# A change to a kernel

A Trainium2 kernel in raw Bass. Each change is traced through the code before it is run; then its result is given, and at the end why.

## The inputs

From the reference program:

~~~python
kernel_name = 'mk_conv_preact_d2_conv_nchw192_cf5e6d'
~~~

The reference program's inputs, by name, type and shape:

~~~text
x: float32 [16, 192, 56, 56]
L0_conv_Wk: float32 [192, 192]
L0_conv_Wv: float32 [192, 192]
L0_conv_Wr: float32 [192, 192]
L0_conv_Wo: float32 [192, 192]
L0_conv_ln_g: float32 [192]
L0_conv_ln_b: float32 [192]
L0_conv_w_decay: float32 [192]
L0_conv_u: float32 [192]
L1_conv_g1: float32 [192]
L1_conv_b1: float32 [192]
L1_conv_g2: float32 [192]
L1_conv_b2: float32 [192]
L1_conv_W_in_x: float32 [384, 192]
L1_conv_W_in_z: float32 [384, 192]
L1_conv_conv_w_f: float32 [384, 4]
L1_conv_conv_b_f: float32 [384]
L1_conv_W_xproj_f: float32 [44, 384]
L1_conv_W_dt_f: float32 [384, 12]
L1_conv_dt_bias_f: float32 [384]
L1_conv_A_log_f: float32 [384, 16]
L1_conv_D_f: float32 [384]
L1_conv_conv_w_b: float32 [384, 4]
L1_conv_conv_b_b: float32 [384]
L1_conv_W_xproj_b: float32 [44, 384]
L1_conv_W_dt_b: float32 [384, 12]
L1_conv_dt_bias_b: float32 [384]
L1_conv_A_log_b: float32 [384, 16]
L1_conv_D_b: float32 [384]
L1_conv_W_out: float32 [192, 384]
L1_conv_b_out: float32 [192]
~~~

## The kernel

This version passes the check below. Parts that the changes do not touch are left out, as marked.

~~~python
from contextlib import ExitStack
import concourse.bass as bass
from concourse import mybir
F32 = mybir.dt.float32
ALU = mybir.AluOpType
ACT = mybir.ActivationFunctionType
B, C, L = 16, 192, 3136
CP, CJ = 96, 2
T, NC = 448, 7
EJ = 3
NS = 16
R = 12
CLAMP = 30.0
NI = 2 * NC
NP = NS // 2
PER = EJ * NP
Q = NI * PER
CHUNK = [(0, c) for c in range(NC)] + [(1, c) for c in reversed(range(NC))]
# ... lines 19 to 21 left out
NV = [0]
# ... lines 23 to 28 left out
class Waits:
    def __init__(self, e):
        self.e, self.at = e, {}
    def wait_ge(self, sem, value):
        if value > self.at.get(sem.num, 0):
            self.e.wait_ge(sem, value)
            self.at[sem.num] = value
def ch(c):
    return slice(c * T, (c + 1) * T)
def rev(ap, s):
    return ap[:, ::-1] if s else ap
def side_schedule():
    pe, act, dve, pool, sp = [], [], [], [], []
# ... lines 42 to 72 left out
    for i in range(NI):
# ... lines 74 to 90 left out
        else:
# ... lines 92 to 103 left out
            sp.append((o + 2.5, "out", i, 0))
            sp.append((t + PER + 4, "yl", i, 0))
        for e in range(EJ):
            t = NP * (EJ * i + e + 1) + LAG - 1
            if not s:
                act.append((t + 0.9, "ye", i, e))
            else:
                dve.append((t + 1.5, "ye", i, e))
# ... lines 112 to 124 stand in the diff
        jobs[name, i, e] = (k, b, used.get(b, 0))
        used[b] = used.get(b, 0) + 1
        if t < -10:
            first = dict(used)
    jobs["cv", 0, 0] = (None, DUBANK, 0)
    return plans, jobs, first
class Steps:
    def __init__(self, plan):
        self.plan, self.next = plan, 0
# ... lines 134 to 140 left out
def build(nc, d, ctx):
    def sb(name, shape, dt=F32):
        return ctx.enter_context(nc.sbuf_tensor(name, shape, dt))
    def sem(name):
        return ctx.enter_context(nc.semaphore(name))
    ident = sb("ident", [128, 128])
    grp = sb("grp", [CP, CP])
    ones = sb("ones", [128, 128])
    w0 = sb("w0", [CP, CJ, 3 * C])
# ... lines 150 to 152 left out
    outb = sb("outb", [CP, CJ])
# ... lines 154 to 158 left out
    wout = sb("wout", [128, EJ, C])
# ... lines 160 to 163 left out
    rep = sb("rep", [128, 128])
    diag = sb("diag", [128, EJ, 4, 128])
    skipd = sb("skipd", [128, 2, EJ, 128])
    zero = sb("zero", [128, EJ, 3])
    vece = [sb(f"vece{s}", [128, 4, EJ]) for s in range(2)]
    tap = sb("tap", [128, 2, EJ * 4])
    mv = sb("mv", [CP, CJ, 2])
    gs = sb("gs", [CP, 6, CJ])
# ... lines 172 to 181 stand in the diff
    dd = nc.dram_tensor("taps", (2, 128, EJ, 4, 128), F32, kind="Internal").ap()
    yd = nc.dram_tensor("y_forward", (NC, 128, EJ, T), F32, kind="Internal").ap()
    def x_of(x, b):
        return x[bass.ds(b, 1)].rearrange("o (j p) n -> p (o j) n", p=CP)
    loads = [
        (ident, d["c_ident"]), (grp, d["c_grp"]), (rep, d["c_rep"]), (ones, d["c_ones"]),
        (w0[:, :, 0:C], d["wk"]), (w0[:, :, C:2 * C], d["wv"]), (w0[:, :, 2 * C:3 * C], d["wr"]),
        (wo[0], d["wo0"]), (wo[1], d["wo1"]), (lnv, d["lnv"]), (wuv[:, :, 0:2], d["wuv"]), (bout, d["b_out"]),
        (wx, d["wx"]), (wz, d["wz"]), (vec1, d["vec1"]), (wout, d["wout"]),
    ]
    for s in range(2):
        loads += [(xpw[s], d[f"xpw{s}"]), (wdt[s], d[f"wdt{s}"]), (Am[s], d[f"alog{s}"]),
                  (vece[s][:, 0:3, :], d[f"vece{s}"]), (tap[:, s, :], d[f"tap{s}"])]
    s_w = sem("weights_loaded")
# ... lines 196 to 210 stand in the diff
                e.wait_ge(s_wg, k + 1)
                e.dma_start(dd[s], diag[:, :, :, :]).then_inc(s_wd, 16)
                e.wait_ge(s_wd, 16 * (k + 2))
        @blk.scalar
        def _(e):
            e.wait_ge(s_w, all_w)
            e.activation(wuv[:, :, 2], wuv[:, :, 0], ACT.Exp).then_inc(s_we, 1)
            for s in range(2):
# ... lines 219 to 224 stand in the diff
            e.wait_ge(s_we, 1)
            e.tensor_scalar(wuv[:, :, 2], wuv[:, :, 2], -1.0, None, ALU.mult, ALU.bypass).then_inc(s_wv, 1)
            e.wait_ge(s_wv, 1)
            e.tensor_tensor(wuv[:, :, 3], wuv[:, :, 2], wuv[:, :, 1], ALU.add).then_inc(s_wv, 1)
            e.wait_ge(s_wv, 2)
            e.tensor_scalar(wuv[:, :, 3], wuv[:, :, 3], 40.0, None, ALU.min, ALU.bypass).then_inc(s_wv, 1)
            e.wait_ge(s_we, 4)
            e.tensor_scalar(wuv[:, :, 3], wuv[:, :, 3], -1.0, None, ALU.add, ALU.bypass)
# ... lines 233 to 243 left out
            for s in range(2):
                e.tensor_scalar(Am[s][:, :, :], Am[s][:, :, :], -1.0, None, ALU.mult, ALU.bypass)
                e.tensor_scalar(vece[s][:, 3, :], vece[s][:, 0, :], CLAMP, None, ALU.add, ALU.bypass)
                for j in range(EJ):
                    e.tensor_scalar(skipd[:, s, j, :], ident[:, :], vece[s][:, 2, j:j + 1], None, ALU.mult, ALU.bypass)
            e.memset(zero[:, :, :], 0.0).then_inc(s_wz, 1)
            for s in (1, 0):
                if not s:
                    e.wait_ge(s_wd, 32)
                for j in range(EJ):
                    for k in range(4):
# ... lines 255 to 264 stand in the diff
            for o in range(CJ):
                e.matmul(ps[0:CP, 0, o:o + 1], wo[0][:, o * CP:(o + 1) * CP], lnv[:, 1, 0:1], start=True, stop=False)
                e.matmul(ps[0:CP, 0, o:o + 1], wo[1][0:64, o * CP:(o + 1) * CP], lnv[0:64, 1, 1:2], start=False,
                         stop=True).then_inc(s_wb, 1)
            for i, (wt, b) in enumerate(((wx, 1), (wz, 3))):
                for o in range(EJ):
                    for j in range(CJ):
# ... lines 272 to 303 stand in the diff
            at[0] += (phase - at[0]) % 4
        n = 1
        for s in shape:
            n *= s
        o = at[0]
        at[0] += n
        assert at[0] <= arena_n, at[0]
        v = arena[0:parts, o:o + n]
        if len(shape) == 2:
            v = v.rearrange("p (a b) -> p a b", a=shape[0])
        elif len(shape) == 3:
            v = v.rearrange("p (a b c) -> p a b c", a=shape[0], b=shape[1])
        return v
    NU = 3 * NC
    MID = NC // 2
    CLOSE = [(MID, MID)] + [(s, c) for s in range(MID + 1, NC) for c in (s, NC - 1 - s)]
# ... lines 320 to 326 left out
    Ot = take(6, T1 + 3, phase=1)[:, :, 0:T1]
    s1 = take(2, T1)
    bq = take(3, 2 * T1)
    kk = take(2, T, phase=0)
    dn = take(3, 2 * T, phase=0)
    rc = take(2, T, phase=2)
    tn = take(2, T, phase=2)
# ... lines 334 to 345 stand in the diff
    b_r, b_r1, b_r2, b_r3, b_rg = (sem("b_" + k) for k in ("recept", "rrelu", "rexp", "rln", "gate"))
    b_ha, b_h, b_mn, b_hc, b_sq, b_vr, b_rl, b_rs, b_hn, b_op, b_xo = (
        sem("b_" + k) for k in ("hadd", "h", "mean", "cent", "sq", "var", "rln2", "rsq", "hn", "out", "x"))
# ... lines 349 to 358 stand in the diff
    def seg(ap):
        return ap.rearrange("p (a b) -> p a b", a=2)[:, :, 1:T1]
    def both(ap):
        return ap.rearrange("p (a b) -> p a b", a=2)
    def late(n):
        s, c = CLOSE[n]
# ... lines 365 to 423 left out
    def layer0_vector(e):
        w = Waits(e)
        for k in range(3):
            e.memset(Ot[:, 2 * k, 0:1], -1e38).then_inc(b_in, 1)
# ... lines 428 to 445 stand in the diff
                if name == "h":
                    i = HDVE.index((n, k))
                    a, b, m, units = both_ways(n, k)
                    w.wait_ge(b_y, units)
                    w.wait_ge(b_rg, m + 1)
                    e.tensor_tensor(a, a, b, ALU.add).then_inc(b_hx, 1)
                    w.wait_ge(b_hx, i + 1)
                    e.tensor_tensor(a, a, sg[:, m, :], ALU.mult).then_inc(b_hv, 1)
# ... lines 454 to 458 left out
                if name == "hc":
                    w.wait_ge(b_mn, n + 1)
                    e.tensor_tensor(ha, ha, o, ALU.subtract).then_inc(b_hc, 1)
                    e.tensor_tensor(hm, hm, rev(o[late_rows, :], f), ALU.subtract).then_inc(b_hc, 1)
                if name == "hn":
                    w.wait_ge(b_rs, n + 1)
                    e.tensor_tensor(ha, ha, o, ALU.mult).then_inc(b_hn, 1)
                    e.tensor_tensor(hm, hm, rev(o[late_rows, :], f), ALU.mult).then_inc(b_hn, 1)
                if name == "xo":
                    x = x1[:, k, ch(c)]
                    w.wait_ge(b_op, nth(n, k) + 1)
                    e.scalar_tensor_tensor(x, half_out(n, k), outb[:, k:k + 1], x, ALU.add, ALU.add).then_inc(b_xo, 1)
                    w.wait_ge(b_xo, nth(n, k) + 1)
                    e.bn_stats(st[:, k, c, :], x).then_inc(b_ag, 1)
# ... lines 473 to 479 left out
        for U in range(ROUNDS):
            if U < NU:
# ... lines 482 to 487 left out
                e.tensor_tensor_scan(Ot[:, 2 * t + s % 2, 1:T1], wuv[:, h, 2:3].to_broadcast([128, T]),
                                     kk[:, U % 2, :], Ot[:, 2 * t + 1 - s % 2, T:T1] if s else -1e38, ALU.add,
                                     ALU.max).then_inc(b_o, 1)
            u = U - 2
            if 0 <= u < NU:
# ... lines 493 to 495 left out
                e.scalar_tensor_tensor(both(dn[:, u % 3, :]), seg(bq[:, u % 3, :]), wuv[:, u % 3 // 2, 3:4],
                                       seg(atile(u)), ALU.mult, ALU.add).then_inc(b_dn, 1)
            side(U - 0.5)
            u = U - 1
            if 0 <= u < NU:
                w.wait_ge(b_eb, u + 1)
                w.wait_ge(b_v, u + 1)
                w.wait_ge(b_bi, 1)
                e.scalar_tensor_tensor(bq[:, u % 3, T1 + 1:2 * T1], ps[:, VB, 0:T], bi[:, u % 3 // 2:u % 3 // 2 + 1],
                                       bq[:, u % 3, 1:T1], ALU.add, ALU.mult).then_inc(b_bv, 1)
            u = U - 3
            if 0 <= u < NU:
                t = tn[:, u % 2, :]
                w.wait_ge(b_tn, u + 1)
                e.scalar_tensor_tensor(t, t, 2.0, rc[:, u % 2, :], ALU.subtract, ALU.mult).then_inc(b_nw, 1)
            u = U - 1
            if 0 <= u < NU:
                w.wait_ge(b_ea, u + 1)
                w.wait_ge(b_bv, u + 1)
                w.wait_ge(b_ca, u - 2)
# ... lines 516 to 522 stand in the diff
        for _ in range(n):
# ... lines 524 to 554 stand in the diff
                if name == "mA":
                    w.wait_ge(b_rg, len(GATES))
# ... lines 557 to 560 left out
                    if s == MID + 2:
                        w.wait_ge(b_kv, NU)
                        w.wait_ge(b_bv, NU)
# ... lines 564 to 583 left out
                if name == "o":
                    for m in two:
# ... lines 586 to 599 left out
                        e.matmul(half_out(m, k), wo[0][:, k * CP:(k + 1) * CP], ys[:, 3 * CLOSE[m][1], :],
                                 start=True, stop=False)
                    for m in two:
# ... lines 603 to 635 stand in the diff
            e.activation(kk[:, u % 2, :], ps[:, KB, 0:T], ACT.Copy).then_inc(b_kv, 1)
        steps = Steps(plan0_act)
        def side(g):
            for name, n, k in steps.due(g):
                o = ps[:, JB[n % 2], 0:T] if name in ("r1", "r2") else stat(n)
                if name == "r1":
                    w.wait_ge(b_r, n + 1)
                    e.activation(o, o, ACT.Relu, bias=bi[:, 2 + GATES[n][0] // 2:3 + GATES[n][0] // 2]).then_inc(b_r1, 1)
                    w.wait_ge(b_r1, n + 1)
                    e.activation(o, o, ACT.Exp, scale=-1.0, bias=CLAMP).then_inc(b_r2, 1)
                if name == "r2":
                    w.wait_ge(b_r2, n + 1)
                    e.activation(o, o, ACT.Ln, bias=1.0).then_inc(b_r3, 1)
                    w.wait_ge(b_r3, n + 1)
                    e.activation(sg[:, n, :], o, ACT.Exp, scale=-1.0, bias=half[:, :]).then_inc(b_rg, 1)
                if name in ("sq", "rs"):
                    s, c = CLOSE[n]
                    rows, f = late(n)
                if name == "sq":
                    w.wait_ge(b_hc, 2 * n + 2)
                    w.wait_ge(b_vr, n - 1)
# ... lines 657 to 665 stand in the diff
                    w.wait_ge(b_rl, n + 1)
                    e.activation(rd[:, n - 3, :] if n > 2 else o, o, ACT.Exp, scale=-0.5).then_inc(b_rs, 1)
        copy(0)
        for U in range(ROUNDS):
# ... lines 670 to 672 left out
            if 0 <= u < NU:
                w.wait_ge(b_dn, u + 1)
                w.wait_ge(b_nw, u - 1)
                e.activation(rc[:, u % 2, :], dn[:, u % 3, 0:T], ACT.Ln).then_inc(b_ln, 1)
                w.wait_ge(b_ln, u + 1)
                e.activation(rc[:, u % 2, :], rc[:, u % 2, :], ACT.Exp, scale=-1.0).then_inc(b_iv, 1)
            side(U - 0.5)
            if U < NU:
                s, t = divmod(U, 3)
                if U + 3 < NU:
                    w.wait_ge(b_o, U + 1)
                    w.wait_ge(b_s1, U - 2)
                    e.activation(Ot[:, 2 * t + 1 - s % 2, 0:1], Ot[:, 2 * t + s % 2, T:T1], ACT.Copy).then_inc(b_ed, 1)
                w.wait_ge(b_s2, U + 1)
                b = bq[:, t, 1:T1]
                e.activation(b, b, ACT.Exp).then_inc(b_eb, 1)
                w.wait_ge(b_s1, U + 1)
                w.wait_ge(b_dn, U - 1)
                e.activation(both(atile(U)), s1[:, U % 2, :].unsqueeze(1).to_broadcast([128, 2, T1]), ACT.Exp,
                             bias=wuv[:, t // 2, 2:3]).then_inc(b_ea, 1)
# ... lines 693 to 718 left out
        for U in range(ROUNDS):
# ... lines 720 to 750 left out
    xc = take(NXC, T, phase=0)
# ... lines 752 to 762 left out
    gy = take(EJ, T)
    gz = take(EJ, T, phase=2)
    zs = take(T, phase=0)
    car = take(2 * EJ, NP)
    tmp = gz[0:CP, :, :]
    plans, jobs, first = side_schedule()
    plan_pe, plan_act, plan_dve, plan_pool, plan_sp = plans
# ... lines 770 to 776 stand in the diff
    c_t1, c_t2, c_t3, c_du, c_dp = (sem("c_" + k) for k in ("tabs", "texp", "tln", "du", "dups"))
    c_z1, c_z2, c_z3, c_z4, c_g = (sem("c_" + k) for k in ("zrel", "zexp", "zln", "zsig", "gate"))
    s_nw, s_xw, s_yw, s_cw, s_dg, s_out = (sem(k) for k in ("n_stored", "xp_stored", "y_stored", "bc_stored",
                                                            "taps_loaded", "x_stored"))
# ... lines 781 to 787 stand in the diff
        if (name, i, e) == ("cv", 0, 0):
            w.wait_ge(c_cd, 4)
            return
        w.wait_ge(c_wt, jobs[name, i, e][0] + 1)
    def bank_of(name, i, e=0):
        return jobs[name, i, e][1]
    def freed(w, name, i, e=0):
        _, b, k = jobs[name, i, e]
        w.wait_ge(c_wf[b], k + 1)
# ... lines 797 to 810 left out
    def product_done(w, q):
        if ON_VECTOR[q // NP % EJ][q % NP]:
            w.wait_ge(c_bv, NV[q + 1])
        else:
            w.wait_ge(c_bp, q + 1 - NV[q + 1])
    def y_free(w, r):
        w.wait_ge(c_ya, min(r, EJ * NC))
        w.wait_ge(c_yv, r - EJ * NC)
# ... lines 819 to 824 stand in the diff
        def job(name, i, k):
            _, b, n = jobs[name, i, k]
            w.wait_ge(c_wf[b], n)
            return ps[:, b, 0:T]
        def side(g):
            for name, i, k in steps.due(g):
                s, c = CHUNK[i]
                if name == "dp":
# ... lines 833 to 835 left out
                    w.wait_ge(c_bv, NV[NP * r])
# ... lines 837 to 839 left out
                if name == "n1":
                    w.wait_ge(c_ns, 2 * i + 2)
# ... lines 842 to 844 left out
                    m.then_inc(c_wt, 1)
                if name == "n2":
# ... lines 847 to 850 left out
                    m.then_inc(c_wt, 1)
# ... lines 852 to 858 left out
                if name == "cv":
# ... lines 860 to 870 left out
                    m.then_inc(c_wt, 1)
                if name == "xp":
# ... lines 873 to 877 left out
                    m.then_inc(c_wt, 1)
                if name == "t":
                    freed(w, "xp", i)
                    o = job(name, i, k)
                    e.matmul(o, wdt[s][:, k * 128:(k + 1) * 128], res[0:R + 1, :], start=True, stop=True).then_inc(c_wt, 1)
                if name == "z":
                    w.wait_ge(s_nl[i % 2], 16 * ((i - NC) // 2 + 1))
                    o = job(name, i, k)
                    for j in range(CJ):
# ... lines 887 to 895 stand in the diff
                    m.then_inc(c_wt, 1)
                if not i:
                    busy(e, *behind.get((name, k), (0, 0)))
        side(-10)
        for g in range(-2, Q + LAG):
            q = g - LAG
            if 0 <= q < Q:
# ... lines 903 to 911 left out
                if p % 2:
                    w.wait_ge(c_mc, q + 1)
                    for a in range(2):
                        for h in range(2):
# ... lines 916 to 918 left out
                            if a:
                                m.then_inc(c_sm, 1)
            side(g)
        side(Q + 200)
    def layer1_vector(e):
        w = Waits(e)
        w.wait_ge(n1.v, n1.vector(e, w, 0))
        e.tensor_scalar(nrm[:, 0, T:2 * T], x1[:, 1, ch(0)], gs[:, 4, 1:2], gs[:, 5, 1:2], ALU.mult,
                        ALU.add).then_inc(c_ns, 1)
        e.memset(xh[0][:, :, 0:3], 0.0).then_inc(c_pad, 1)
# ... lines 929 to 940 stand in the diff
                if name == "nc":
                    filled(w, "n1", i)
                    b = bank_of("n1", i)
                    o = nrm[:, i % 2, 0:T]
                    e.tensor_tensor(o, o, ps[0:CP, b, 0:T], ALU.subtract).then_inc(c_nc, 1)
                    o = nrm[:, i % 2, T:2 * T]
                    e.tensor_tensor(o, o, ps[0:CP, b, 0:T], ALU.subtract).then_inc(c_wf[b], 1)
                if name == "nq":
                    freed(w, "n1", i)
                    o = nrm[:, i % 2, T:2 * T]
                    e.tensor_tensor(tmp[:, 1, :], o, o, ALU.mult).then_inc(c_nq, 1)
                if name == "nm":
                    w.wait_ge(c_nr, i + 1)
                    for j in range(CJ):
                        o = nrm[:, i % 2, j * T:j * T + T]
                        e.tensor_tensor(o, o, tmp[:, 2, :], ALU.mult).then_inc(c_nm, 1)
                if name == "cd":
                    freed(w, "x", i, k)
                    o = ps[:, DUBANK, 0:T]
                    for q in range(4):
                        h, g = xh[0][:, k, q:q + T], tap[:, 0, 4 * k + q:4 * k + q + 1]
                        w.wait_ge(c_cd, q)
                        if not q:
                            e.tensor_scalar(o, h, g, None, ALU.mult, ALU.bypass).then_inc(c_cd, 1)
                        else:
                            e.scalar_tensor_tensor(o, h, g, o, ALU.mult, ALU.add).then_inc(c_cd, 1)
# ... lines 967 to 990 left out
        def product(q):
            r, i, k, p, s = pair(q)
            w.wait_ge(c_dp, r + 1)
            b_loaded(w, i, p)
            w.wait_ge(c_sc, q - NB + 1)
            e.tensor_tensor(two(bb[:, q % NB, :]), ps[:, DUBANK, 0:T].unsqueeze(1).to_broadcast([128, 2, T]),
                            br[:, p - 1:p + 1, :], ALU.mult).then_inc(c_bv, 1)
        def scan(q):
            r, i, k, p, s = pair(q)
            w.wait_ge(c_ex, 2 * q + 2)
            product_done(w, q)
            w.wait_ge(c_rs, q + 1)
            w.wait_ge(c_mc, q - NH + 1)
            w.wait_ge(c_ca, q - NH + 1)
            n = p - p % 2 + s
            e.tensor_tensor_scan(rev(hh[:, q % NH, 0:W2], s), rev(decays(q)[:, 0:W2], s), rev(bb[:, q % NB, 0:W2], s),
                                 car[:, 2 * k + p % 2, n:n + 1] if i % NC else 0.0, ALU.mult, ALU.add).then_inc(c_sc, 1)
        side(-10)
        for g in range(-AHEAD, Q):
            if g >= 0:
                scan(g)
            if g + AHEAD < Q and ON_VECTOR[(g + AHEAD) // NP % EJ][(g + AHEAD) % NP]:
                product(g + AHEAD)
            side(g)
        side(Q + 200)
    def layer1_scalar(e):
        e.preload_act_table_set("natural_log_exp_and_others")
# ... lines 1018 to 1027 stand in the diff
                        filled(w, "x", i - 2, EJ - 1)
                        w.wait_ge(s_nw, 16 * (i - 1))
                    for j in range(CJ if i else 1):
                        e.activation(nrm[:, i % 2, j * T:j * T + T], x1[:, j, ch(c)], ACT.Identity,
                                     scale=gs[:, 4, j:j + 1], bias=gs[:, 5, j:j + 1]).then_inc(c_ns, 1)
                if name == "nq":
                    freed(w, "n1", i)
                    w.wait_ge(c_nc, i + 1)
# ... lines 1036 to 1038 left out
                if name == "nr":
# ... lines 1040 to 1042 left out
                    e.activation(rs, ps[0:CP, b, 0:T], ACT.Ln, bias=eps[0:CP, :]).then_inc(c_wf[b], 1)
                    freed(w, "n2", i)
                    e.activation(rs, rs, ACT.Exp, scale=-0.5).then_inc(c_nr, 1)
# ... lines 1046 to 1050 left out
                if name == "xe":
# ... lines 1052 to 1056 left out
                    e.activation(xh[i % 2][:, k, 3:T + 3], ps[:, b, 0:T], ACT.Identity,
                                 bias=bxz[:, 0, k:k + 1]).then_inc(c_wf[b], 1)
                if name == "c1":
# ... lines 1060 to 1063 left out
                    e.activation(xc[:, r % NXC, :], ps[:, bank_of("cv", i, k), 0:T], ACT.Relu,
                                 bias=vece[s][:, 3, k:k + 1]).then_inc(c_c1, 1)
# ... lines 1066 to 1127 left out
        def decay(q):
# ... lines 1129 to 1134 left out
            for a in range(2):
                n = p - p % 2 + a
                e.activation(two(decays(q))[:, a, :], dt2[:, r % NR2, p % 2, :], ACT.Exp,
                             scale=Am[s][:, 2 * k + p % 2, n:n + 1]).then_inc(c_ex, 1)
# ... lines 1139 to 1162 left out
    def layer1_pool(e):
# ... lines 1164 to 1167 left out
        def side(g):
            for name, i, k in steps.due(g):
# ... lines 1170 to 1183 left out
                if name == "g":
                    freed(w, "z", i, k)
                    e.tensor_tensor(gz[:, k, :], gz[:, k, :], zs[:, :], ALU.mult).then_inc(c_g, 1)
        def product(q):
            r, i, k, p, s = pair(q)
            spread(w, s_du, r % NR2, r)
            b_loaded(w, i, p)
            w.wait_ge(c_sc, q - NB + 1)
            e.tensor_tensor(two(bb[:, q % NB, :]), du2[:, r % NR2, :].unsqueeze(1).to_broadcast([128, 2, T]),
                            br[:, p:p + 2, :], ALU.mult).then_inc(c_bp, 1)
        def output(q):
            r, i, k, p, s = pair(q)
            w.wait_ge(c_sc, q + 1)
            w.wait_ge(s_cl[p // 2], 32 * (i + 1))
            w.wait_ge(c_sm, q - NPR + 1)
            e.tensor_tensor(pr[:, q % NPR, :].rearrange("p (a b) -> p a b", a=2), two(hh[:, q % NH, :]),
                            cr[:, p - p % 2:p - p % 2 + 2, :], ALU.mult).then_inc(c_mc, 1)
        side(-10)
        for g in range(-AHEAD, Q + 1):
            if g >= 1:
                output(g - 1)
            if g + AHEAD < Q and not ON_VECTOR[(g + AHEAD) // NP % EJ][(g + AHEAD) % NP]:
                product(g + AHEAD)
            side(g)
        side(Q + 200)
    def layer1_sync(e, xnext, xout):
        w = Waits(e)
        for name, i, k in Steps(plan_sp).due(Q + 200):
            if name == "dg":
# ... lines 1213 to 1218 stand in the diff
                e.dma_start(nd[c], nrm[:, i % 2, :].rearrange("p (j t) -> p j t", j=CJ)).then_inc(s_nw, 16)
            if name == "nl":
                w.wait_ge(s_nw, 16 * NC)
                if i - 2 >= NC:
                    filled(w, "z", i - 2, EJ - 1)
                else:
                    filled(w, "x", i - 2, EJ - 1)
                e.dma_start(nrm[:, i % 2, :].rearrange("p (j t) -> p j t", j=CJ), nd[c]).then_inc(s_nl[i % 2], 16)
# ... lines 1227 to 1258 left out
            if name in ("dd", "de"):
# ... lines 1260 to 1262 left out
                w.wait_ge(c_ex, 2 * NP * (r - NR2 + 1))
# ... lines 1264 to 1266 left out
            if name == "ud":
                r = EJ * i + k
                w.wait_ge(c_du, r + 1)
                w.wait_ge(c_bp, NP * (r - NR2 + 1) - NV[NP * max(r - NR2 + 1, 0)])
# ... lines 1271 to 1273 left out
            if name == "ys":
                w.wait_ge(c_ya, EJ * (i + 1))
                e.dma_start(yd[i], gy[:, :, :]).then_inc(s_yw, 16)
            if name == "yl":
                w.wait_ge(s_yw, 16 * NC)
                if i > NC:
                    w.wait_ge(c_sm, PER * i)
                e.dma_start(yf[:, :, :], yd[c]).then_inc(s_yl[i % 2], 16)
# ... lines 1282 to 1291 stand in the diff
        with nc.Block() as blk:
            @blk.gpsimd
            def _(e):
                for q in sems1:
# ... lines 1296 to 1301 left out
        with nc.Block() as blk:
            @blk.sync
            def _(e):
                layer1_sync(e, xnext, xout)
            blk.gpsimd(layer1_pool)
            blk.scalar(layer1_scalar)
            blk.vector(layer1_vector)
            blk.tensor(layer1_tensor)
# ... lines 1310 to 1316 stand in the diff
    import concourse.bacc as bacc
    from concourse.bass_utils import run_bass_kernel_spmd
    v = {k: np.asarray(a) for k, a in inputs.items()}
# ... lines 1320 to 1344 left out
    for s, sfx in enumerate("fb"):
        w = wt(v[l1 + "W_xproj_" + sfx], 128)
        xp = np.zeros((128, EJ, 64), np.float32)
# ... lines 1348 to 1363 left out
~~~

## The check

Each version is built for the chip and then run in the instruction-level simulator with its race detector on. The run must end, and the outputs must be finite and agree with the reference within bounds. A version can fail by a data race, a semaphore race, a deadlock, NaN or inf, wrong values, a read of memory that it has not written, or a refusal by the build. The simulator fills memory that was never written with NaN and refuses most reads of bytes that still belong to an earlier tile.

## Change 1, to the kernel above

~~~diff
--- before.py
+++ after.py
@@ -112,13 +112,19 @@
         if not s:
             sp.append((t + 1.5, "ys", i, 0))
     sp += [(PER * (NC - 2) + 13, "dg", 1, 0), (PER * (NI - 2) + 13, "dg", 0, 0)]
-    dve += [(PER * (i + 2) + 12 if i < NI - 2 else Q + 5, "st", CHUNK[i][1], 0) for i in range(NC, NI - 1)]
+    sp.append((PER * NC, "pl", NI - 1, 0))
+    dve += [(PER * (i + 2) + 12 if i < NI - 2 else Q - 9, "st", CHUNK[i][1], 0) for i in range(NC, NI - 1)]
+    dve += [(Q - 20, "st", 0, 0), (Q - 8.5, "ga", 0, 0), (Q - 6.5, "gb", 0, 0), (Q - 4.5, "gc", 0, 0), (Q - 2.5, "gd", 0, 0),
+            (Q - 0.5, "gi", 0, 0)]
+    pe += [(Q - 7.5, "gm", 0, 0), (Q - 5.5, "gv", 0, 0), (Q - 1.5, "gw", 0, 0), (Q + 0.2, "oa", NI - 1, 0),
+           (Q + 0.3, "oa", NI - 1, 1), (Q + 0.4, "gk", 0, 0)]
+    act.append((Q - 3.5, "ge", 0, 0))
     plans = [sorted(p, key=lambda a: a[0]) for p in (pe, act, dve, pool, sp)]
     jobs, used, until = {}, {}, {}
-    last = dict(n1="nc", n2="nr", x="xe", cv="xc", xp="p1", t="td", z="z4", o="ou")
+    last = dict(n1="nc", n2="nr", x="xe", cv="xc", xp="p1", t="td", z="z4", o="ou", gm="gi")
     read = {(name, i, e): t for p in plans[1:4] for t, name, i, e in p}
     release = {(name, i, e): read.get((last.get(name), i, e)) for _, name, i, e in plans[0]}
-    for k, (t, name, i, e) in enumerate(a for a in plans[0] if a[1] != "dp"):
+    for k, (t, name, i, e) in enumerate(a for a in plans[0] if a[1] not in ("dp", "gv", "gw", "gk", "oa")):
         banks = WBANK if t >= -10 else [*WBANK, 0, 1, 2, 3]
         b = banks[k % len(banks)] if t < -10 else min(banks, key=lambda n: until.get(n, -99))
         until[b] = release[name, i, e]
@@ -172,10 +178,14 @@
     st = sb("st", [CP, CJ, NC, 6])
     eps = sb("eps", [128, 1])
     x1 = sb("x1", [CP, CJ, L])
-    arena_n = 38656
+    x0 = sb("x0", [CP, CJ, T])
+    ws = sb("ws", [CP, CJ, 3 * C])
+    bi = sb("bi", [128, 4])
+    arena_n = 36800
     arena = sb("arena", [128, arena_n])
     ps = ctx.enter_context(nc.psum_tensor("ps", [128, 8, 512], F32))
     s_ld = [sem(f"x_loaded{c}") for c in range(NC)]
+    s_last = sem("last_x_stored")
     cd = nc.dram_tensor("bc_rows", (2, 2 * NS, T), F32, kind="Internal").ap()
     nd = nc.dram_tensor("x_normed", (NC, CP, CJ, T), F32, kind="Internal").ap()
     xd = nc.dram_tensor("x_projected", (NC + 1, 128, EJ, T), F32, kind="Internal").ap()
@@ -196,15 +206,119 @@
     s_we = sem("weights_exp")
     s_wv = sem("weights_vec")
     s_wb = sem("weights_bias")
+    s_ws, s_wm = sem("first_stats"), sem("first_mean")
     s_wz, s_wg, s_wd = sem("zero_set"), sem("taps_built"), sem("taps_stored")
     all_w = 16 * len(loads)
+    class Norm:
+        def __init__(self, ph, banks):
+            self.v, self.t, self.a = sem(ph + "_stat_vec"), sem(ph + "_stat_sum"), sem(ph + "_stat_exp")
+            self.pm, self.pv = (ps[0:CP, b, 0:CJ] for b in banks)
+        def vector(self, e, w, base):
+            w.wait_ge(self.t, 1)
+            e.tensor_tensor(gs[:, 0, :], mv[:, :, 0], self.pm, ALU.subtract).then_inc(self.v, 1)
+            w.wait_ge(self.v, base + 1)
+            e.tensor_tensor(gs[:, 1, :], gs[:, 0, :], gs[:, 0, :], ALU.mult).then_inc(self.v, 1)
+            w.wait_ge(self.v, base + 2)
+            e.tensor_tensor(gs[:, 2, :], mv[:, :, 1], gs[:, 1, :], ALU.add).then_inc(self.v, 1)
+            w.wait_ge(self.t, 2)
+            e.tensor_scalar(gs[:, 3, :], self.pv, 1e-5, None, ALU.add, ALU.bypass).then_inc(self.v, 1)
+            w.wait_ge(self.a, 2)
+            e.scalar_tensor_tensor(gs[:, 5, :], self.pm, -1.0, gs[:, 4, :], ALU.mult, ALU.mult).then_inc(self.v, 1)
+            return base + 5
+        def tensor(self, e, w, base):
+            w.wait_ge(self.v, base)
+            e.matmul(self.pm, grp[:, :], mv[:, :, 0], start=True, stop=True).then_inc(self.t, 1)
+            w.wait_ge(self.v, base + 3)
+            e.matmul(self.pv, grp[:, :], gs[:, 2, :], start=True, stop=True).then_inc(self.t, 1)
+        def scalar(self, e, w, base):
+            w.wait_ge(self.v, base + 4)
+            e.activation(gs[:, 3, :], gs[:, 3, :], ACT.Ln).then_inc(self.a, 1)
+            w.wait_ge(self.a, 1)
+            e.activation(gs[:, 4, :], gs[:, 3, :], ACT.Exp, scale=-0.5).then_inc(self.a, 1)
+    b_v0, b_t0, b_a0, b_ws, b_bm, b_bi, b_k = (sem("b_" + k) for k in (
+        "stat_vec", "stat_sum", "stat_exp", "scaled", "bias_sum", "bias", "k"))
+    KB = 4
+    def chunk_of(c):
+        return x1[:, :, ch(c)] if c else x0[:, :, :]
+    def product(e, b, m, s, t):
+        f, r = chunk_of(s), chunk_of(NC - 1 - s)
+        o = C * m
+        for i in range(CJ):
+            last = dict(start=i == 0, stop=i == 1)
+            if t == 0:
+                k = e.matmul(ps[:, b, 0:T], ws[:, i, o:o + 128], f[:, i, :], **last)
+            if t == 1:
+                k = e.matmul(ps[:, b, 0:T], ws[:, i, o:o + 128], rev(r[:, i, :], 1), **last)
+            if t == 2:
+                e.matmul(ps[0:64, b, 0:T], ws[:, i, o + 128:o + C], f[:, i, :], **last)
+                k = e.matmul(ps[64:128, b, 0:T], ws[:, i, o + 128:o + C], rev(r[:, i, :], 1), **last)
+        return k
+    class Before:
+        def __init__(self, e, w):
+            self.e, self.w = e, w
+        def merge(self):
+            for j in range(CJ):
+                self.e.bn_aggr(mv[:, j, :], st[:, j, :, :].rearrange("p a b -> p (a b)")).then_inc(b_v0, 1)
+        def mean(self, b):
+            self.w.wait_ge(b_v0, 2)
+            return self.e.matmul(ps[0:CP, b, 0:CJ], grp[:, :], mv[:, :, 0], start=True, stop=True)
+        def square(self, b):
+            e, w = self.e, self.w
+            e.tensor_tensor(gs[:, 0, :], mv[:, :, 0], ps[0:CP, b, 0:CJ], ALU.subtract).then_inc(b_v0, 1)
+            w.wait_ge(b_v0, 3)
+            e.tensor_tensor(gs[:, 1, :], gs[:, 0, :], gs[:, 0, :], ALU.mult).then_inc(b_v0, 1)
+            w.wait_ge(b_v0, 4)
+            e.tensor_tensor(gs[:, 2, :], mv[:, :, 1], gs[:, 1, :], ALU.add).then_inc(b_v0, 1)
+        def variance(self, b):
+            self.w.wait_ge(b_v0, 5)
+            self.e.matmul(ps[0:CP, b, CJ:2 * CJ], grp[:, :], gs[:, 2, :], start=True, stop=True).then_inc(b_t0, 1)
+        def shift(self, b):
+            self.w.wait_ge(b_t0, 1)
+            self.e.tensor_scalar(gs[:, 3, :], ps[0:CP, b, CJ:2 * CJ], 1e-5, None, ALU.add, ALU.bypass).then_inc(b_v0, 1)
+        def root(self):
+            e, w = self.e, self.w
+            w.wait_ge(b_v0, 6)
+            e.activation(gs[:, 3, :], gs[:, 3, :], ACT.Ln).then_inc(b_a0, 1)
+            w.wait_ge(b_a0, 1)
+            e.activation(gs[:, 4, :], gs[:, 3, :], ACT.Exp, scale=-0.5).then_inc(b_a0, 1)
+        def scale(self, b):
+            e, w = self.e, self.w
+            w.wait_ge(b_a0, 2)
+            e.scalar_tensor_tensor(gs[:, 5, :], ps[0:CP, b, 0:CJ], -1.0, gs[:, 4, :], ALU.mult, ALU.mult).then_inc(b_v0, 1)
+            for i in range(CJ):
+                e.tensor_scalar(ws[:, i, :], w0[:, i, :], gs[:, 4, i:i + 1], None, ALU.mult, ALU.bypass).then_inc(b_ws, 1)
+        def bias(self, b):
+            e = self.e
+            self.w.wait_ge(b_v0, 7)
+            for m in (1, 2):
+                for k in range(2):
+                    n = 2 * CJ + 2 * (m - 1) + k
+                    o = ps[:, b, n:n + 1]
+                    for i in range(CJ):
+                        g = gs[:, 5, i:i + 1]
+                        if not k:
+                            a = e.matmul(o, w0[:, i, C * m:C * m + 128], g, start=i == 0, stop=i == 1)
+                        else:
+                            e.matmul(o[0:64, :], w0[:, i, C * m + 128:C * m + C], g, start=i == 0, stop=i == 1)
+                            a = e.matmul(o[64:128, :], w0[:, i, C * m + 128:C * m + C], g, start=i == 0, stop=i == 1)
+            a.then_inc(b_bm, 1)
+        def biases(self, b):
+            e = self.e
+            self.w.wait_ge(b_bm, 1)
+            e.tensor_copy(bi[:, 0:2], ps[:, b, 2 * CJ:2 * CJ + 2]).then_inc(b_bi, 1)
+            return e.tensor_scalar(bi[:, 2:4], ps[:, b, 2 * CJ + 2:2 * CJ + 4], CLAMP, None, ALU.add, ALU.bypass)
+        def first_keys(self):
+            self.w.wait_ge(b_ws, 2)
+            self.w.wait_ge(s_ld[0], 16)
+            product(self.e, KB, 0, 0, 0).then_inc(b_k, 1)
     with nc.Block() as blk:
         @blk.sync
         def _(e):
             for dst, src in loads:
                 e.dma_start(dst[:], src).then_inc(s_w, 16)
             for c in range(NC):
-                e.dma_start(x1[:, :, ch(c)], x_of(d["x"], 0)[:, :, ch(c)]).then_inc(s_ld[c], 16)
+                e.dma_start(chunk_of(c), x_of(d["x"], 0)[:, :, ch(c)]).then_inc(s_ld[c], 16)
+            e.dma_start(x1[:, :, ch(0)], x_of(d["x"], 0)[:, :, ch(0)]).then_inc(s_last, 16)
             e.wait_ge(s_wz, 1)
             e.dma_start(xd[NC][:, :, 0:3], zero[:, :, :]).then_inc(s_wd, 16)
             for k, s in enumerate((1, 0)):
@@ -219,6 +333,7 @@
                 e.activation(Am[s][:, :, :], Am[s][:, :, :], ACT.Exp).then_inc(s_we, 1)
             e.wait_ge(s_wv, 3)
             e.activation(wuv[:, :, 3], wuv[:, :, 3], ACT.Exp).then_inc(s_we, 1)
+            Before(e, e).root()
         @blk.vector
         def _(e):
             e.wait_ge(s_w, all_w)
@@ -255,10 +370,18 @@
                         m = e.tensor_scalar(diag[:, j, k, :], ident[:, :], tap[:, s, 4 * j + k:4 * j + k + 1], None,
                                             ALU.mult, ALU.bypass)
                 m.then_inc(s_wg, 1)
-            for c in range(1, NC):
+            for c in range(NC):
                 e.wait_ge(s_ld[c], 16)
                 for j in range(CJ):
-                    e.bn_stats(st[:, j, c, :], x1[:, j, ch(c)])
+                    e.bn_stats(st[:, j, c, :], chunk_of(c)[:, j, :]).then_inc(s_ws, 1)
+            e.wait_ge(s_ws, 2 * NC)
+            p = Before(e, e)
+            p.merge()
+            e.wait_ge(s_wm, 1)
+            p.square(3)
+            p.shift(3)
+            p.scale(3)
+            p.biases(3)
         @blk.tensor
         def _(e):
             e.wait_ge(s_w, all_w)
@@ -272,32 +395,11 @@
                         m = e.matmul(ps[:, 1 + i, o:o + 1], wt[:, j, o * 128:(o + 1) * 128], vec1[:, b, j:j + 1],
                                      start=j == 0, stop=j == 1)
                     m.then_inc(s_wb, 1)
-    class Norm:
-        def __init__(self, ph, banks):
-            self.v, self.t, self.a = sem(ph + "_stat_vec"), sem(ph + "_stat_sum"), sem(ph + "_stat_exp")
-            self.pm, self.pv = (ps[0:CP, b, 0:CJ] for b in banks)
-        def vector(self, e, w, base):
-            w.wait_ge(self.t, 1)
-            e.tensor_tensor(gs[:, 0, :], mv[:, :, 0], self.pm, ALU.subtract).then_inc(self.v, 1)
-            w.wait_ge(self.v, base + 1)
-            e.tensor_tensor(gs[:, 1, :], gs[:, 0, :], gs[:, 0, :], ALU.mult).then_inc(self.v, 1)
-            w.wait_ge(self.v, base + 2)
-            e.tensor_tensor(gs[:, 2, :], mv[:, :, 1], gs[:, 1, :], ALU.add).then_inc(self.v, 1)
-            w.wait_ge(self.t, 2)
-            e.tensor_scalar(gs[:, 3, :], self.pv, 1e-5, None, ALU.add, ALU.bypass).then_inc(self.v, 1)
-            w.wait_ge(self.a, 2)
-            e.scalar_tensor_tensor(gs[:, 5, :], self.pm, -1.0, gs[:, 4, :], ALU.mult, ALU.mult).then_inc(self.v, 1)
-            return base + 5
-        def tensor(self, e, w, base):
-            w.wait_ge(self.v, base)
-            e.matmul(self.pm, grp[:, :], mv[:, :, 0], start=True, stop=True).then_inc(self.t, 1)
-            w.wait_ge(self.v, base + 3)
-            e.matmul(self.pv, grp[:, :], gs[:, 2, :], start=True, stop=True).then_inc(self.t, 1)
-        def scalar(self, e, w, base):
-            w.wait_ge(self.v, base + 4)
-            e.activation(gs[:, 3, :], gs[:, 3, :], ACT.Ln).then_inc(self.a, 1)
-            w.wait_ge(self.a, 1)
-            e.activation(gs[:, 4, :], gs[:, 3, :], ACT.Exp, scale=-0.5).then_inc(self.a, 1)
+            p = Before(e, e)
+            p.mean(3).then_inc(s_wm, 1)
+            p.variance(3)
+            p.bias(3)
+            p.first_keys()
     at = [0]
     def take(*shape, parts=128, phase=None):
         if phase is not None:
@@ -334,12 +436,9 @@
     sq = take(4, T)
     tt = take(8, T, parts=CP, phase=2)
     rd = take(4, T)
-    ws = take(CJ, 3 * C, parts=CP)
-    bi = take(4)
-    n0 = Norm("b", (0, 1))
-    b_ag, b_in, b_ws, b_bm, b_bi = (sem("b_" + k) for k in ("aggr", "init", "scaled", "bias_sum", "bias"))
-    b_k, b_v, b_kv, b_o, b_ed, b_s2, b_s1, b_eb, b_ea = (sem("b_" + k) for k in
-                                                         ("k", "v", "kcopy", "max", "edge", "db", "da", "eb", "ea"))
+    b_ag, b_in = (sem("b_" + k) for k in ("aggr", "init"))
+    b_v, b_kv, b_o, b_ed, b_s2, b_s1, b_eb, b_ea = (sem("b_" + k) for k in
+                                                         ("v", "kcopy", "max", "edge", "db", "da", "eb", "ea"))
     b_bv, b_sc, b_dn, b_ca, b_ln, b_iv, b_tn, b_nw, b_y = (sem("b_" + k) for k in
                                                            ("bv", "scan", "dennum", "carry", "ln", "inv", "newt",
                                                             "newton", "y"))
@@ -349,10 +448,10 @@
     b_hx, b_hv = sem("b_hadd_v"), sem("b_h_v")
     b_xb, b_t, b_xa = sem("b_x_biased"), sem("b_out_scaled"), sem("b_x_added")
     s_sw = [sem(f"y_swapped{s}") for s in range(MID + 1)]
-    sems0 = [n0.v, n0.t, n0.a, b_ag, b_in, b_ws, b_bm, b_bi, b_k, b_v, b_kv, b_o, b_ed, b_s2, b_s1, b_eb, b_ea, b_bv,
+    sems0 = [b_v0, b_t0, b_a0, s_last, b_ag, b_in, b_ws, b_bm, b_bi, b_k, b_v, b_kv, b_o, b_ed, b_s2, b_s1, b_eb, b_ea, b_bv,
              b_sc, b_dn, b_ca, b_ln, b_iv, b_tn, b_nw, b_y, b_r, b_r1, b_r2, b_r3, b_rg, b_ha, b_h, b_mn, b_hc, b_sq,
              b_vr, b_rl, b_rs, b_hn, b_op, b_xo, b_hx, b_hv, b_xb, b_t, b_xa, *s_sw, *s_ld]
-    KB, VB, JB = 4, 5, (6, 7)
+    VB, JB = 5, (6, 7)
     def atile(u):
         b = 2 * (u % 2)
         return ps[:, b:b + 2, :].rearrange("p a b -> p (a b)")[:, 0:2 * T1]
@@ -428,18 +527,6 @@
             e.memset(bq[:, k, 0:T1 + 1:T1], 0.0).then_inc(b_in, 1)
         for k in range(2):
             e.memset(s1[:, k, 0:1], -1e38).then_inc(b_in, 1)
-        w.wait_ge(s_ld[0], 16)
-        for j in range(CJ):
-            e.bn_stats(st[:, j, 0, :], x1[:, j, ch(0)]).then_inc(b_ag, 1)
-        w.wait_ge(b_ag, 2)
-        for j in range(CJ):
-            e.bn_aggr(mv[:, j, :], st[:, j, :, :].rearrange("p a b -> p (a b)")).then_inc(n0.v, 1)
-        w.wait_ge(n0.v, n0.vector(e, w, 2))
-        for i in range(CJ):
-            e.tensor_scalar(ws[:, i, :], w0[:, i, :], gs[:, 4, i:i + 1], None, ALU.mult, ALU.bypass).then_inc(b_ws, 1)
-        w.wait_ge(b_bm, 1)
-        e.tensor_copy(bi[:, 0:2], ps[:, JB[0], 0:2]).then_inc(b_bi, 1)
-        e.tensor_scalar(bi[:, 2:4], ps[:, JB[0], 2:4], CLAMP, None, ALU.add, ALU.bypass).then_inc(b_bi, 1)
         steps = Steps(plan0_dve)
         def side(g):
             for name, n, k in steps.due(g):
@@ -516,7 +603,7 @@
                 w.wait_ge(b_in, 8)
                 e.tensor_tensor_scan(atile(u), atile(u), bq[:, u % 3, :], 0.0, ALU.mult, ALU.add).then_inc(b_sc, 1)
             side(U)
-        w.wait_ge(b_ag, 2 + 2 * NC)
+        w.wait_ge(b_ag, 2 * NC)
         for j in range(CJ):
             e.bn_aggr(mv[:, j, :], st[:, j, :, :].rearrange("p a b -> p (a b)"))
     def busy(e, n, b):
@@ -524,31 +611,17 @@
             e.matmul(ps[:, b, 0:3 * 128], ident[:, :], skipd[:, 0, :, :].rearrange("p a b -> p (a b)"), start=True, stop=True)
     def layer0_tensor(e):
         w = Waits(e)
-        n0.tensor(e, w, 2)
-        def product(b, m, s, t):
-            f, r = x1[:, :, ch(s)], x1[:, :, ch(NC - 1 - s)]
-            o = C * m
-            for i in range(CJ):
-                last = dict(start=i == 0, stop=i == 1)
-                if t == 0:
-                    k = e.matmul(ps[:, b, 0:T], ws[:, i, o:o + 128], f[:, i, :], **last)
-                if t == 1:
-                    k = e.matmul(ps[:, b, 0:T], ws[:, i, o:o + 128], rev(r[:, i, :], 1), **last)
-                if t == 2:
-                    e.matmul(ps[0:64, b, 0:T], ws[:, i, o + 128:o + C], f[:, i, :], **last)
-                    k = e.matmul(ps[64:128, b, 0:T], ws[:, i, o + 128:o + C], rev(r[:, i, :], 1), **last)
-            return k
         def keys(u):
             w.wait_ge(b_kv, u)
-            product(KB, 0, *divmod(u, 3)).then_inc(b_k, 1)
+            product(e, KB, 0, *divmod(u, 3)).then_inc(b_k, 1)
         steps = Steps(plan0_pe)
         def side(g):
             for name, n, k in steps.due(g):
                 if name == "r":
                     t, s = GATES[n]
-                    w.wait_ge(b_bi, 2)
+                    w.wait_ge(b_bi, 1)
                     w.wait_ge(b_rg, n - 1)
-                    product(JB[n % 2], 2, s, t).then_inc(b_r, 1)
+                    product(e, JB[n % 2], 2, s, t).then_inc(b_r, 1)
                     continue
                 two = (n, n + 1) if n else (n,)
                 s = CLOSE[n][0]
@@ -603,33 +676,19 @@
                         rows, f = late(m)
                         e.matmul(half_out(m, k), wo[1][rows, k * CP:(k + 1) * CP], rev(ys[rows, 3 * s + 2, :], f),
                                  start=False, stop=True).then_inc(b_op, 1)
-        w.wait_ge(b_ws, 2)
-        keys(0)
-        for m in (1, 2):
-            for k in range(2):
-                o = ps[:, JB[0], 2 * (m - 1) + k:2 * (m - 1) + k + 1]
-                for i in range(CJ):
-                    g = gs[:, 5, i:i + 1]
-                    if not k:
-                        a = e.matmul(o, w0[:, i, C * m:C * m + 128], g, start=i == 0, stop=i == 1)
-                    else:
-                        e.matmul(o[0:64, :], w0[:, i, C * m + 128:C * m + C], g, start=i == 0, stop=i == 1)
-                        a = e.matmul(o[64:128, :], w0[:, i, C * m + 128:C * m + C], g, start=i == 0, stop=i == 1)
-        a.then_inc(b_bm, 1)
         for U in range(ROUNDS):
             if U + 1 < NU:
                 keys(U + 1)
             side(U - 0.5)
             if U < NU:
                 w.wait_ge(b_bv, U)
-                product(VB, 1, *divmod(U, 3)).then_inc(b_v, 1)
+                product(e, VB, 1, *divmod(U, 3)).then_inc(b_v, 1)
             side(U)
         w.wait_ge(b_rs, 5)
         busy(e, 6, KB)
     def layer0_scalar(e):
         e.preload_act_table_set("natural_log_exp_and_others")
         w = Waits(e)
-        n0.scalar(e, w, 2)
         def copy(u):
             w.wait_ge(b_k, u + 1)
             w.wait_ge(b_s2, u - 1)
@@ -657,9 +716,10 @@
                     e.activation(sq[:, 2 * (n % 2), :], ys[:, 3 * c, :], ACT.Square).then_inc(b_sq, 1)
                     e.activation(sq[rows, 2 * (n % 2) + 1, :], ys[rows, 3 * s + 2, :], ACT.Square).then_inc(b_sq, 1)
                 if name == "xb":
-                    x = x1[:, k, ch(CLOSE[n][1])]
+                    c = CLOSE[n][1]
                     w.wait_ge(b_v, NU)
-                    e.activation(x, x, ACT.Identity, bias=outb[:, k:k + 1]).then_inc(b_xb, 1)
+                    w.wait_ge(s_last, 16)
+                    e.activation(x1[:, k, ch(c)], chunk_of(c)[:, k, :], ACT.Identity, bias=outb[:, k:k + 1]).then_inc(b_xb, 1)
                 if name == "rs":
                     w.wait_ge(b_vr, n + 1)
                     e.activation(o, o, ACT.Ln, bias=eps[:, :]).then_inc(b_rl, 1)
@@ -770,7 +830,7 @@
     n1 = Norm("c", (5, 6))
     c_ex, c_rs, c_bv, c_bp, c_sc, c_ca, c_mc, c_sm, c_ya, c_yv = (
         sem("c_" + k) for k in ("decay", "reset", "bprod_v", "bprod_p", "scan", "carry", "mulc", "sum", "yfwd", "ybwd"))
-    c_wt, c_cd = sem("c_job"), sem("c_conv_v")
+    c_wt, c_cd, c_st = sem("c_job"), sem("c_conv_v"), sem("c_stat")
     c_wf = [sem(f"c_free{b}") for b in range(8)]
     c_ns, c_nc, c_nq, c_nr, c_nm = (sem("c_" + k) for k in ("nsc", "ncen", "nsq", "nrs", "nrm"))
     c_pad, c_xh, c_c1, c_c2, c_c3, c_c4 = (sem("c_" + k) for k in ("pad", "halo", "crel", "cexp", "cln", "csig"))
@@ -781,7 +841,7 @@
     s_xl, s_nl, s_yl = ([sem(f"{k}{b}") for b in range(2)] for k in ("xp_loaded", "n_loaded", "y_loaded"))
     s_dt, s_du = ([sem(f"{k}{b}") for b in range(n)] for k, n in (("dt_spread", 2 * NR2), ("du_spread", NR2)))
     s_bl, s_cl = ([sem(f"{k}{G}") for G in range(4)] for k in ("b_loaded", "c_loaded"))
-    sems1 = [n1.v, n1.t, n1.a, c_ex, c_rs, c_bv, c_bp, c_sc, c_ca, c_mc, c_sm, c_ya, c_yv, c_wt, c_cd, *c_wf, c_ns, c_nc,
+    sems1 = [n1.v, n1.t, n1.a, c_ex, c_rs, c_bv, c_bp, c_sc, c_ca, c_mc, c_sm, c_ya, c_yv, c_wt, c_cd, c_st, *c_wf, c_ns, c_nc,
              c_nq, c_nr, c_nm, c_pad, c_xh, c_c1, c_c2, c_c3, c_c4, c_t1, c_t2, c_t3, c_du,
              c_dp, c_z1, c_z2, c_z3, c_z4, c_g, s_nw, s_xw, s_yw, s_cw, s_dg, s_out, *s_xl, *s_nl, *s_yl, *s_dt, *s_du, *s_bl, *s_cl]
     def filled(w, name, i, e=0):
@@ -819,6 +879,7 @@
     def layer1_tensor(e):
         w = Waits(e)
         n1.tensor(e, w, 0)
+        before = Before(e, w)
         busy(e, 2, DUBANK)
         steps = Steps(plan_pe)
         behind = {("n1", 0): (2, DUBANK), ("n2", 0): (3, DUBANK), ("cv", 2): (3, YBANK), ("xp", 0): (1, YBANK)}
@@ -887,9 +948,24 @@
                         m = e.matmul(o, wz[:, j, k * 128:(k + 1) * 128], nrm[:, i % 2, j * T:j * T + T], start=j == 0,
                                      stop=j == 1)
                     m.then_inc(c_wt, 1)
+                if name == "gm":
+                    job(name, i, k)
+                    before.mean(bank_of("gm", 0)).then_inc(c_wt, 1)
+                if name == "gv":
+                    before.variance(bank_of("gm", 0))
+                if name == "gw":
+                    before.bias(bank_of("gm", 0))
+                if name == "gk":
+                    w.wait_ge(c_bv, NV[Q])
+                    before.first_keys()
+                if name == "oa":
+                    o = job("o", i, k)
+                    for j in range(EJ - 1):
+                        w.wait_ge(c_yv, EJ * (i - NC) + j + 1)
+                        e.matmul(o[0:CP, :], wout[:, j, k * CP:(k + 1) * CP], gy[:, j, :], start=j == 0, stop=False)
                 if name == "o":
                     o = job(name, i, k)
-                    for j in range(EJ):
+                    for j in range(EJ - 1 if i == NI - 1 else 0, EJ):
                         w.wait_ge(c_yv, EJ * (i - NC) + j + 1)
                         m = e.matmul(o[0:CP, :], wout[:, j, k * CP:(k + 1) * CP], gy[:, j, :],
                                      start=j == 0, stop=j == EJ - 1)
@@ -929,12 +1005,30 @@
         for b in DECAY:
             e.memset(ps[:, b, T:T1], 0.0)
         steps = Steps(plan_dve)
+        before = Before(e, w)
         def side(g):
             for name, i, k in steps.due(g):
                 if name == "st":
                     w.wait_ge(s_ld[i], 16)
                     for j in range(CJ):
-                        e.bn_stats(st[:, j, i, :], x1[:, j, ch(i)])
+                        e.bn_stats(st[:, j, i, :], chunk_of(i)[:, j, :]).then_inc(c_st, 1)
+                    continue
+                if name == "ga":
+                    w.wait_ge(c_st, 2 * NC)
+                    before.merge()
+                    continue
+                if name == "gb":
+                    filled(w, "gm", 0)
+                    before.square(bank_of("gm", 0))
+                    continue
+                if name == "gc":
+                    before.shift(bank_of("gm", 0))
+                    continue
+                if name == "gd":
+                    before.scale(bank_of("gm", 0))
+                    continue
+                if name == "gi":
+                    before.biases(bank_of("gm", 0)).then_inc(c_wf[bank_of("gm", 0)], 1)
                     continue
                 s, c = CHUNK[i]
                 r = EJ * i + k
@@ -1018,10 +1112,13 @@
         w = Waits(e)
         n1.scalar(e, w, 0)
         steps = Steps(plan_act)
+        before = Before(e, w)
         def side(g):
             for name, i, k in steps.due(g):
                 s, c = CHUNK[i]
                 r = EJ * i + k
+                if name == "ge":
+                    before.root()
                 if name == "ns":
                     w.wait_ge(n1.v, 5)
                     if i > 1:
@@ -1213,6 +1310,9 @@
                 filled(w, "cv", NC - 1 if i else NI - 1, EJ - 1)
                 e.dma_start(diag[:, :, :, :], dd[i]).then_inc(s_dg, 16)
                 continue
+            if name == "pl":
+                e.dma_start(x0[:, :, :], xnext[:, :, ch(0)]).then_inc(s_ld[0], 16)
+                continue
             s, c = CHUNK[i]
             if name == "nw":
                 w.wait_ge(c_nm, 2 * i + 2)
@@ -1282,10 +1382,13 @@
             if name == "out":
                 freed(w, "o", i, 0)
                 freed(w, "o", i, 1)
+                if not c:
+                    e.dma_start(xout[:, :, ch(c)], x1[:, :, ch(c)]).then_inc(s_last, 16)
+                    continue
                 e.dma_start(xout[:, :, ch(c)], x1[:, :, ch(c)]).then_inc(s_out, 16)
                 w.wait_ge(s_out, 16 * (i - NC + 1))
                 e.dma_start(x1[:, :, ch(c)], xnext[:, :, ch(c)]).then_inc(s_ld[c], 16)
-        w.wait_ge(s_out, 16 * NC)
+        w.wait_ge(s_out, 16 * (NC - 1))
         w.wait_ge(s_dg, 32)
     with nc.Fori(0, B) as b:
         xnext, xout = x_of(d["x"][1:B + 1], b), x_of(d["out"], b)
@@ -1310,7 +1413,7 @@
     with nc.Block() as blk:
         @blk.sync
         def _(e):
-            for k in s_ld:
+            for k in (s_last, *s_ld):
                 e.wait_ge(k, 16)
 def kernel(**inputs):
     import numpy as np
~~~

### Trace

1. Hunks in order.
 - Schedule: `pl` on sync; `st` 0, `ga`..`gd` and `gi` on vector; `gm`, `gv`, `gw`, `oa`, `gk` on tensor; `ge` on scalar. The `st` of chunk 1 moves from Q+5 to Q-9.
 - Buffers: `x0`, `ws` and `bi` leave or stay outside the arena, which goes from 38656 to 36800. `s_last` is new.
 - Setup: `Norm` moves. `Before`, `product`, `first_keys` (bank 4) and setup statistics in bank 3 are added, with `s_ws` and `s_wm`.
 - Arena and semaphore lists: `n0` goes; `b_v0`, `b_t0`, `b_a0` and `s_last` enter `sems0`.
 - Layer 0: prologues removed, `b_ag` target 2*NC, `b_bi` target 1, `xb` reads `chunk_of(c)`.
 - Layer 1: `c_st`, new handlers, `pl`, and `out` of chunk 0 on `s_last`.
 - Tail: waits for `s_last` too.

2. Setup chain. There are 7 chunks × 2 increments on `s_ws` = 14, which equals `2 * NC`. `merge` brings `b_v0` to 2, `mean` waits for 2, and `s_wm` lets `square` start. `square` reaches 3, 4, 5; `variance` waits 5 and raises `b_t0`. `shift` reaches 6, `root` waits 6 and takes `b_a0` to 1 then 2. `scale` waits 2, reaches 7 and raises `b_ws` twice. `bias` waits 7; `biases` waits `b_bm` 1. The chain has no cycle.

3. Can two engines meet in bank 3? The PE writes columns 0:2, then 2:4 only after `b_v0` 5, when the PSUM read of `square` is done. It writes columns 4 to 7 after 7, once `shift` and the PSUM read in `scale` are done. The DVE then touches only SBUF until `b_bm`. Other setup biases use banks 0, 1 and 2, and `first_keys` uses bank 4. By the PSUM rule in the Trainium skill, different banks do not collide. Columns: n = 4 + 2(m-1) + k gives 4, 5, 6, 7, read as 4:6 and 6:8. This closes.

4. Accumulation flags. Each column's pair finishes before the next column starts. For k=1 the partitions 0:64 and 64:128 are separate quadrants, which the Trainium skill states are independent. Earlier columns keep their data because a start clears bits only.

5. Hand-over to layer 0. `b_k` is 1, so `copy(0)` passes; `keys(1)` waits `b_kv` 1. `b_bi` is 1 and matches both waits. The second write to `bi` in setup has no increment, but the Block ends before layer 0 reads it. `b_ag`: the two former `st` increments are gone, and the target falls by 2. `b_in` still gives 3+3+2 = 8.

6. Does layer 1 find these semaphores at zero? They all sit in `sems0`, beside `s_ld`, which layer 1 already raises for the next trip. The clearing lines are left out. `ga` comes at Q-8.5, far after any clear that serves `s_ld[6]`. `pl` at PER*NC = 168 is earlier than the first `out`, but still behind earlier sync steps.

7. Statistics in layer 1. Q = 336. `st` runs for chunks 6..1 and for 0: 7 × 2 = 14 on `c_st`, the value `ga` waits for. Order at the end: 316 `st` 0, 324 chunk 2, 327 chunk 1, 327.5 `ga`. Are `gs[:, 4:6]` still read by `ns`? The backward half loads `nrm` by `nl`, so the norm of layer 1 is finished by about the middle. `mv` was read by `n1` at the start.

8. Can the late chain lock the in-order queues? `gm` PE 328.5, `gb` DVE 329.5, `gv` PE 330.5, `gc` DVE 331.5, `ge` ACT 332.5, `gd` DVE 333.5, `gw` PE 334.5, `gi` DVE 335.5. Each waits only on an earlier slot of another engine or on an earlier instruction of its own engine, and PE's main work at slot g handles q = g - LAG, behind the scans. No cycle.

9. `st` of chunk 1 at 327 waits for `s_ld[1]`, raised after `out` of i=12. The last `ye` of i=12 is at 8*39+LAG-1+1.5 = 312.5+LAG, then `o`, then its reader. It locks only if that reader is a DVE step later than 327. LAG and the `o` lines are left out; a small LAG leaves room.

10. Job bookkeeping. `gm` is counted in `jobs` and raises `c_wt` once; `gv`, `gw`, `gk` and `oa` are excluded and raise none, so the k+1 targets hold. `last` maps `gm` to `gi`, which raises `c_wf` of its bank. After `gm` with i=0, `busy` gets (0, 0) and issues nothing.

11. `oa` opens both `o` groups with j=0,1; `o` for i=13 then runs only j=2 with start false and stop true. The waits are `c_yv` 19 and 20. The second needs sums through q=327, done at PE slot 327+LAG; `oa` falls due at slot 336. This holds for LAG up to 9. Is the bank the same for k=0 and 1? The first's release time is later than `gm`'s Q-0.5, so `min` picks another. Closed subject to unseen LAG.

12. `gk` writes bank 4 after `c_bv` reaches NV[Q], meaning every DVE product has read DUBANK. It also waits `b_ws` 2 and `s_ld[0]`. DUBANK's number is left out, but the wait fits 4. The PE itself made the earlier writes there.

13. Chunk 0. `x0` is loaded by `pl` after layer 0's reads ended at the Block; its readers wait on `s_ld[0]`. `x1` chunk 0 is stored on `s_last` and next written by `xb`, which waits 16. `xb` rebuilds it from `x0`, as chunk 0 is no longer reloaded. Whether every half of chunk 0 goes through `xb` rather than a plain `xo` read lies in left-out plan lines. `s_out` now counts 6 stores, matching `NC - 1`, and i=12 waits 96. The tail waits for the last store.

14. Space. Added: 896+1152+4 = 2052 words; removed: 1856. Growth is 784 bytes per partition, small; neither arena's total can be formed. `product`, `KB` and `b_k` are defined before use, and local functions named `product` do not reach inside `Before`.

15. Weighing: no printed line gives a certain fault. The riskiest access is the in-flight store of `x1` chunk 0 against `xb` in the next trip, closed by `w.wait_ge(s_last, 16)`. What remains is a possible hang from LAG at steps 9 and 11, or a space assert. The forecast is a pass.

Verdict before the run: it passes the check (chance of passing: 73 in 100).

### Result

The version passed the check. It also gave the right result on a Trainium2 chip.

## Why change 1 passed

A near version deadlocked:

~~~text
DeadlockException: Deadlock detected!
simulate(): machine quiescent with 54 timeline(s) still parked — deadlock:
  core 0 I-1156: parked on SemWait { wait: SyncWait { sync_type: semaphore, id: 126, ant_name: Some("b_v"), wait_mode: sem_ge_imm, wait_value: Some(2), wait_reg: None }, receive_overhead_ns: 7 }
  core 0 I-1589: parked on SemWait { wait: SyncWait { sync_type: semaphore, id: 122, ant_name: Some("b_bias"), wait_mode: sem_ge_imm, wait_value: Some(2), wait_reg: None }, receive_overhead_ns: 29 }
[cut]
~~~

From that version to this one:

~~~diff
--- before.py
+++ after.py
@@ -382,5 +382,5 @@
             p.shift(3)
             p.scale(3)
-            p.biases(3).then_inc(b_bi, 1)
+            p.biases(3)
         @blk.tensor
         def _(e):
@@ -620,5 +620,5 @@
                 if name == "r":
                     t, s = GATES[n]
-                    w.wait_ge(b_bi, 2)
+                    w.wait_ge(b_bi, 1)
                     w.wait_ge(b_rg, n - 1)
                     product(e, JB[n % 2], 2, s, t).then_inc(b_r, 1)
~~~

The count on `b_bi` must reach the value waited for, whether the bias work ran in setup or at the end of the previous trip. `biases` raises it once, on `e.tensor_copy(bi[:, 0:2]`; its returned instruction is free for the caller. Setup now calls `p.biases(3)` with nothing added. Layer 1 calls `before.biases(bank_of("gm", 0)).then_inc(c_wf[bank_of("gm", 0)], 1)`, which spends that increment on the bank. Both give `b_bi` 1, and `w.wait_ge(b_bi, 1)` asks for no more. The missing count for `bi[:, 2:4]` does no harm: its readers stand in a later Block.

The near version gave 2 from setup through `.then_inc(b_bi, 1)`, but still 1 from layer 1, against `w.wait_ge(b_bi, 2)`. Its message shows an instruction parked on `b_bias` at value 2, and another on `b_v` at 2: likely the tensor queue at step `r` and a consumer of its next value product. By the code's counts this is likely a trip after the first; the message names no trip, and the lines that clear `sems0` are not printed. The rule, from the code: each producer path must reach the value waited for.

The trace in hindsight. The forecast was right. Step 5 comes nearest, setting `b_bi` at 1 against both waits, but it counts the setup path only; the layer 1 path, where `gi` gives its returned increment to `c_wf`, is never counted, and this is where the near version broke. Steps 2 to 4, 7, 8 and 14 recount correctly. One sentence of step 12 is too broad: the PE did not make all the earlier writes to DUBANK, since the vector step `cd` also writes `ps[:, DUBANK, 0:T]`; that is early in the trip and does not change the verdict. Steps 6, 9, 11, 12 and 13 rested on left-out lines: the clearing of `sems0`, LAG, the `o` lines, the number of DUBANK, and the plan of `xb`. The pass settles that no hang or space refusal follows from them in this build.

To carry over. When a loop's prologue moves into both a one-time setup and the tail of the previous trip, count every semaphore the loop waits on along each path, including the increment that a caller attaches to a returned instruction.
